# A change to a kernel

A Trainium2 kernel in raw Bass. Each change is traced through the code before it is run; then its result is given, and at the end why.

## The inputs

From the reference program:

~~~python
kernel_name = 'mk_adaln_d1_jaxref_r8_1b6c1e'
~~~

The reference program's inputs, by name, type and shape:

~~~text
L0_attn_hidden_states: float32 [2, 1024, 128]
L0_attn_W_in: float32 [512, 128]
L0_attn_W_x: float32 [40, 256]
L0_attn_W_dt: float32 [256, 8]
L0_attn_b_dt: float32 [256]
L0_attn_A_log: float32 [256, 16]
L0_attn_W_bc: float32 [32, 256]
L0_attn_W_zy: float32 [256, 256]
L0_attn_W_mix: float32 [256, 256]
L0_attn_D: float32 [256]
L0_attn_ln_gamma: float32 [256]
L0_attn_ln_beta: float32 [256]
L0_attn_W_out: float32 [128, 256]
L0_ffn_Ws1: float32 [128, 512]
L0_ffn_bs1: float32 [512]
L0_ffn_Ws2: float32 [256, 128]
L0_ffn_bs2: float32 [128]
L0_ffn_We1: float32 [12, 128, 768]
L0_ffn_be1: float32 [12, 768]
L0_ffn_We2: float32 [12, 384, 128]
L0_ffn_be2: float32 [12, 128]
L0_ffn_Wr: float32 [128, 12]
L0_ffn_br: float32 [12]
L0_c: float32 [2, 128]
L0_wmod: float32 [128, 768]
~~~

## The kernel

This version passes the check below. Parts that the changes do not touch are left out, as marked.

~~~python
import concourse.bass as bass
from concourse import mybir
from concourse.alu_op_type import AluOpType as ALU
from contextlib import ExitStack
import numpy as np
F32 = mybir.dt.float32
U32 = mybir.dt.uint32
ACT = mybir.ActivationFunctionType
AX = mybir.AxisListType
NB, L, DM = 2, 1024, 128
DI, NS, RK = 256, 16, 8
T = 256
NC = L // T
NT = T // 128
NTT = NB * NT
EV = 9
STEP = 0.99
EPS = 1e-5
NTILE = DI * NS // 128
NG = 8
UC = EV * NB
XW = DI + 2 * NS
NE, HR, HS = 12, 384, 256
TAU = 1.5
TOK = NB * T
P_BACK, P_FORTH, P_MIX, P_REP = ((1, 1), (2, 1), (4, 0), (6, 1))
A_SPLIT = (5, 6, 8, 2, 4)
PLACE = dict(zip(("D_STATS", "D_NORM", "D_UPDATE", "D_NORMS", "D_INPUTS"), (3, 4, 6, 8, 9)))
def log1p_coefficients(degree):
    k = np.arange(degree + 1)
    at = 0.5 + 0.5 * np.cos(np.pi * (k + 0.5) / (degree + 1))
    fit = np.polynomial.chebyshev.Chebyshev.fit(at, np.log1p(at) / at, degree, domain=[0, 1])
    return [float(x) for x in fit.convert(kind=np.polynomial.polynomial.Polynomial).coef]
def adaln_block_kernel(nc, hidden, WinT, WxT, Wdt9, AlogS, WbcT, WzyT, WmixT, chanT, WoutT,
                       Ws1, bs1T, Ws2, bs2T, We1, be1T, We2, be2, Wr, br, cT, wmod, consts, out):
    ctx = ExitStack()
    with ctx:
        def sb(name, shape, dt=F32):
            return ctx.enter_context(nc.sbuf_tensor(name, shape, dt))
        def ps(name, shape):
            return ctx.enter_context(nc.psum_tensor(name, shape, F32))
        def sem(name):
            return ctx.enter_context(nc.semaphore(name))
        ident = sb("ident", [128, 128])
# ... lines 45 to 54 left out
        Aneg = sb("Aneg", [128, NTILE])
# ... lines 56 to 68 left out
        X = sb("X", [128, NTT, DM])
        nx = sb("nx", [128, NTT, DM])
        hT = sb("hT", [128, TOK])
        xT = sb("xT", [128, 2, TOK])
        dlow = sb("dlow", [RK + 1, TOK])
        delta = sb("delta", [128, NTT, DI])
        xm = sb("xm", [128, NTT, XW])
        decay = sb("decay", [128, NTILE, NB, T])
# ... lines 77 to 86 left out
        Bn = sb("Bn", [128, NB, NT, NS])
        U = sb("U", [128, 4, NT, 8, 128])
        cexp = sb("cexp", [128, NT, NS, 32])
        crep = sb("crep", [128, NB, 4, T])
        hring = sb("hring", [128, 4, 4, T])
        gring = sb("gring", [128, 4, 4, T])
        yTs = sb("yTs", [128, 2, T])
        st = sb("st", [128, NTT, 6])
        mv = sb("mv", [128, NTT, 2])
        sd = sb("sd", [128, NTT])
# ... lines 97 to 100 left out
        ups = ps("ups", [128, 4, 512])
        yps = ps("yps", [128, 2, 512])
        mm = ps("mm", [128, 2, 512])
# ... lines 104 to 108 left out
        x_mm = sem("x_mm"); x_T = sem("x_T"); dl_mm = sem("dl_mm"); dl_sb = sem("dl_sb")
        dt_mm = sem("dt_mm"); xm_mm = sem("xm_mm"); xm_sb = sem("xm_sb"); dt_abs = sem("dt_abs")
        dt_exp = sem("dt_exp"); dt_relu = sem("dt_relu"); poly = sem("poly"); delta_ok = sem("delta_ok")
        drep_p = sem("drep_p"); drep_a = sem("drep_a"); dbank = sem("dbank"); decay_ok = sem("decay_ok")
        y_zero = sem("y_zero")
        mix_mm = sem("mix_mm"); bc_mm = sem("bc_mm"); bc_ok = sem("bc_ok"); m_step = sem("m_step"); bc_sd = sem("bc_sd")
        rn_ok = sem("rn_ok"); v_ok = sem("v_ok"); bn_ok = sem("bn_ok"); xd_ok = sem("xd_ok")
        cexp_ok = sem("cexp_ok"); crep_mm = sem("crep_mm"); crep_ok = sem("crep_ok")
        quarter = sem("quarter"); u_ok = sem("u_ok"); scanned = sem("scanned"); carried = sem("carried")
        g_ok = sem("g_ok"); summed = sem("summed"); y_ev = sem("y_ev"); y_t = sem("y_t")
        l_stat = sem("l_stat"); l_agg = sem("l_agg"); l_sd = sem("l_sd"); l_rs = sem("l_rs")
        l_n = sem("l_n"); n_T = sem("n_T"); gy_ok = sem("gy_ok"); y_head = sem("y_head"); y_new = sem("y_new")
# ... lines 121 to 129 left out
        f_sc = sem("f_sc"); f_t = sem("f_t"); x_out = sem("x_out"); stored = sem("stored")
        def alone(eng):
            eng.nop(nofuse=True)
        flat = decay[:, :, :, :].rearrange("p a b t -> p (a b t)")
        we1 = flat[:, 0:NE * 2 * HR].rearrange("p (e f) -> p e f", e=NE)
        o1 = NE * 2 * HR
        we2 = flat[:, o1:o1 + NE * HR].rearrange("p (e k f) -> p e k f", e=NE, k=3)
        o2 = o1 + NE * HR
        ws1 = flat[:, o2:o2 + 2 * HS]
        ws2 = flat[:, o2 + 2 * HS:o2 + 3 * HS].rearrange("p (k f) -> p k f", k=2)
        uflat = U[:, :, :, :, :].rearrange("p q t d n -> p (q t d n)")
        drep = uflat.rearrange("p (x k n d) -> p x k n d", x=8, k=8, n=4)
        hflat = hring[:, :, :, :].rearrange("p s j t -> p (s j t)")
        gflat = gring[:, :, :, :].rearrange("p s j t -> p (s j t)")
        sT = gflat[:, 0:2 * TOK].rearrange("p (k t) -> p k t", k=2)
        wmods = hflat[:, 0:6 * DM]
        dabs, dexp_, drelu, dpoly = (hflat[:, 1024 * k:1024 * (k + 1)] for k in range(4))
        NW = 14 + 2 + 2 + 2
        def geg(e):
            return hflat[:, (e % 2) * 1536:(e % 2) * 1536 + 1536].rearrange("p (k t) -> p k t", k=3)
        def actw(e):
            return gflat[:, (e % 2) * 1536:(e % 2) * 1536 + 1536].rearrange("p (k t) -> p k t", k=3)
# ... lines 152 to 164 left out
        def abank(n):
            return ups[:, n % 3, :]
        def gbank(n):
            return (ups[:, 3, :], yps[:, 0, :], yps[:, 1, :])[n % 3]
# ... lines 169 to 171 left out
            def load(dst, src, s=w_in):
                sp.dma_start(dst, src).then_inc(s, 16)
# ... lines 174 to 214 left out
        NFW = 3 + 2 * NE + 2
        @block.gpsimd
        def _(pool):
# ... lines 218 to 220 left out
            nc.gpsimd.memset(ones[:, :], 1.0).then_inc(setup_pool, 1)
            def multiply(u, b, first=False):
                for g in range(NG):
                    q = g // 2
                    if g == 0:
                        pool.wait_ge(crep_ok, u * 2 + 2)
                    pool.wait_ge(scanned, u * 16 + 2 * g + 2)
                    if not (first and g < 4):
                        pool.wait_ge(summed, u * 8 + g - 3)
                    nc.gpsimd.tensor_tensor(
                        gring[:, g % 4, :, :], hring[:, g % 4, :, :],
                        crep[:, b, q:q + 1, :].to_broadcast([128, 4, T]), ALU.mult).then_inc(g_ok, 1)
            with pool.Fori(0, NC) as c:
                pool.wait_ge(x_mid, c + 1)
                alone(pool)
                nc.gpsimd.memset(yT[:, :, :, :], 0.0).then_inc(y_zero, 1)
                pool.wait_ge(delta_ok, c + 1)
                alone(pool)
                for k in range(2):
                    nc.gpsimd.tensor_copy(
                        drep[:, k, :, :, :],
                        delta[:, k, :].rearrange("p (k o d) -> p k o d", k=8, o=1).to_broadcast([128, 8, 4, 32])
                    ).then_inc(drep_p, 1)
                multiply(c * UC, 0, first=True)
                with pool.Fori(0, EV - 1) as i:
                    u = c * UC + i * 2
# ... lines 247 to 249 left out
            with pool.Fori(0, NC) as c:
                for e in range(NE):
                    n = e + 1
                    pool.wait_ge(wb_sb, c * NE + e + 1)
                    pool.wait_ge(geglu, c * (3 * NE + 2) + 3 * e + 3)
                    if e >= 2:
                        pool.wait_ge(down, c * (NE + 1) + e - 1)
                    nc.gpsimd.tensor_tensor(
                        actw(e), geg(e),
# ... lines 259 to 261 left out
        def _(act):
            A = nc.scalar.activation
            act.wait_ge(w_in, 16 * NW)
            A(silc[:, :], silc[:, :], ACT.Silu).then_inc(silu_c, 1)
            A(Aneg[:, :], Aneg[:, :], ACT.Exp).then_inc(a_exp, 1)
            def v_times_b(vu, b, h, first=False):
                q = h // 2
                if h == 0:
                    act.wait_ge(bn_ok, vu + 1)
                    act.wait_ge(v_ok, vu + 1)
                if not first and h % 2 == 0:
                    act.wait_ge(u_ok, vu * 16 + 4 * q - 12)
                for n in (2 * (h % 2), 2 * (h % 2) + 1):
                    for tt in range(NT):
                        last = A(U[:, q, tt, :, 32 * n:32 * n + 32],
                                 v[:, b, tt, :].rearrange("p (k d) -> p k d", k=8),
                                 ACT.Copy, scale=Bn[:, b, tt, 4 * q + n:4 * q + n + 1])
                if h % 2:
                    last.then_inc(quarter, 1)
            def form(vu, b, first=False):
                act.wait_ge(bc_ok, vu + 1)
                A(sdb[:, :, :], ss[:, :, :], ACT.Sqrt).then_inc(bc_sd, 1)
                act.wait_ge(rn_ok, vu + 1)
                for tt in range(NT):
                    A(cexp[:, tt, :, :], bcs[:, tt, 1, :].rearrange("p (n o) -> p n o", o=1).to_broadcast([128, NS, 32]),
                      ACT.Copy, scale=rn[:, tt, 1:2]).then_inc(cexp_ok, 1)
                for h in range(A_SPLIT[3]):
                    v_times_b(vu, b, h, first)
                act.wait_ge(crep_mm, vu + 1)
                for k in range(2):
                    A(crep[:, b, 2 * k:2 * k + 2, :].rearrange("p q t -> p (q t)"), mm[:, k, :],
                      ACT.Copy).then_inc(crep_ok, 1)
                for h in range(A_SPLIT[3], A_SPLIT[4]):
                    v_times_b(vu, b, h, first)
            def slot(u, b, norm=True, last=False, nxt=True, first=False):
                w, o = u - 1, 1 - b
                if norm:
                    for blk in range(2):
                        act.wait_ge(summed, w * 8 + 7 + blk)
                        A(yTs[:, blk, :], yps[:, blk, 0:T], ACT.Copy).then_inc(y_ev, 1)
                for h in range(A_SPLIT[4], A_SPLIT[0]):
                    v_times_b(u, b, h, first)
                if norm:
                    act.wait_ge(l_agg, w * 2 + 2)
                    A(sd[:, 0:NT], mv[:, 0:NT, 1], ACT.Sqrt, bias=EPS).then_inc(l_sd, 1)
                for h in range(A_SPLIT[0], A_SPLIT[1]):
                    v_times_b(u, b, h, first)
                if norm:
                    evac_norm(w, o, last)
                for h in range(A_SPLIT[1], 8):
                    v_times_b(u, b, h, first)
                if nxt:
                    form(u + 1, o)
            def evac_norm(w, b, last=False):
                act.wait_ge(n_T, w + 1)
                for blk in range(2):
                    src = mm[:, 1, blk * T:(blk + 1) * T]
                    if last:
                        A(yT[:, b, blk, 1:T + 1], src, ACT.Identity, bias=chan[:, blk, 1:2],
                          scale=chan[:, blk, 0:1]).then_inc(gy_ok, 1)
                    else:
                        A(gy[:, blk, :], src, ACT.Identity, bias=damp[:, blk, 1:2],
                          scale=damp[:, blk, 0:1]).then_inc(gy_ok, 1)
            with act.Fori(0, NC) as c:
                act.wait_ge(ln1_agg, c * NTT + NTT)
                A(sd[:, :], mv[:, :, 1], ACT.Sqrt, bias=EPS).then_inc(ln1_sd, 1)
                for k in range(2):
                    act.wait_ge(x_mm, c * 2 + k + 1)
                    A(xT[:, k, :], ups[:, k, :], ACT.Copy).then_inc(x_T, 1)
                act.wait_ge(setup_pool, 1)
                act.wait_ge(dl_mm, c + 1)
                A(dlow[0:RK, :], mm[0:RK, 1, :], ACT.Copy).then_inc(dl_sb, 1)
                act.wait_ge(dt_mm, c + 1)
                A(dabs, ups[:, 2:4, :].rearrange("p k t -> p (k t)"), ACT.Abs).then_inc(dt_abs, 1)
                act.wait_ge(dt_abs, c + 1)
                A(dexp_, dabs, ACT.Exp, scale=-1.0).then_inc(dt_exp, 1)
                A(drelu, ups[:, 2:4, :].rearrange("p k t -> p (k t)"), ACT.Relu).then_inc(dt_relu, 1)
                act.wait_ge(xm_mm, c + 1)
                A(xm[:, 0:2, :], mm[:, :, 0:XW], ACT.Copy).then_inc(xm_sb, 1)
                A(xm[:, 2:4, :], yps[:, :, 0:XW], ACT.Copy).then_inc(xm_sb, 1)
                act.wait_ge(delta_ok, c + 1)
                for k in range(2, 4):
                    A(drep[:, k, :, :, :],
                      delta[:, k, :].rearrange("p (k o d) -> p k o d", k=8, o=1).to_broadcast([128, 8, 4, 32]),
                      ACT.Copy).then_inc(drep_a, 1)
                act.wait_ge(a_neg, 1)
                for k in range(8):
                    act.wait_ge(dbank, c * 8 + k + 1)
                    for q in range(4):
                        tile = (2 * q + k // 4) * 4 + k % 4
                        last = A(decay[:, tile, :, :].rearrange("p b t -> p (b t)"), ups[:, k % 4, :], ACT.Exp,
                                 scale=Aneg[:, tile:tile + 1])
                    last.then_inc(decay_ok, 1)
                form(c * UC, 0, first=True)
                slot(c * UC, 0, norm=False, first=True)
                with act.Fori(0, EV - 1) as i:
                    u = c * UC + i * 2
                    slot(u + 1, 1)
# ... lines 360 to 362 left out
                for blk in range(2):
                    act.wait_ge(summed, (w + 1) * 8 + 7 + blk)
                    A(yTs[:, blk, :], yps[:, blk, 0:T], ACT.Copy).then_inc(y_ev, 1)
                act.wait_ge(l_agg, (w + 1) * 2 + 2)
                A(sd[:, 0:NT], mv[:, 0:NT, 1], ACT.Sqrt, bias=EPS).then_inc(l_sd, 1)
                evac_norm(w + 1, 1, last=True)
                for m in range(2):
                    act.wait_ge(z_mm, c * 2 + m + 1)
                    A(sT[:, m, :], ups[:, m, :], ACT.Silu).then_inc(z_silu, 1)
            act.wait_ge(fw_in, 16 * NFW)
            with act.Fori(0, NC) as c:
# ... lines 374 to 393 left out
        def _(dve):
            V = nc.vector
# ... lines 396 to 423 left out
            for k in (1, 4):
                V.tensor_scalar(modT[:, k, :], modT[:, k, :], 1.0, None, ALU.add).then_inc(gates, 1)
            dve.wait_ge(gates, 10)
            def norms(vu, b):
                dve.wait_ge(bc_mm, vu + 1)
                V.tensor_copy(bcs[:, :, :, :].rearrange("p t k n -> p (t k n)"), mm[:, 1, 0:NT * 2 * NS]).then_inc(m_step, 1)
                dve.wait_ge(m_step, vu * 3 + 1)
                V.tensor_tensor(sq[:, :, :, :], bcs[:, :, :, :], bcs[:, :, :, :], ALU.mult).then_inc(m_step, 1)
                dve.wait_ge(m_step, vu * 3 + 2)
                V.tensor_reduce(ss[:, :, :], sq[:, :, :, :], AX.X, ALU.add).then_inc(m_step, 1)
                dve.wait_ge(m_step, vu * 3 + 3)
                V.tensor_scalar(ss[:, :, :], ss[:, :, :], EPS * EPS, None, ALU.max).then_inc(bc_ok, 1)
            def inputs(vu, b):
                row = slice(b * NT, (b + 1) * NT)
                dve.wait_ge(bc_sd, vu + 1)
                V.reciprocal(rn[:, :, :], sdb[:, :, :]).then_inc(rn_ok, 1)
                dve.wait_ge(rn_ok, vu + 1)
                V.tensor_tensor(Bn[:, b, :, :], bcs[:, :, 0, :], rn[:, :, 0:1].to_broadcast([128, NT, NS]),
                                ALU.mult).then_inc(bn_ok, 1)
                dve.wait_ge(mix_mm, vu + 1)
                V.tensor_tensor(v[:, b, :, :], mm[:, 0, :].rearrange("p (t d) -> p t d", t=NT), delta[:, row, :], ALU.mult).then_inc(v_ok, 1)
                V.tensor_tensor(xD[:, b, :, :], mm[:, 0, :].rearrange("p (t d) -> p t d", t=NT),
                                Dbc[:, :].rearrange("p (o d) -> p o d", o=1).to_broadcast([128, NT, DI]),
                                ALU.mult).then_inc(xd_ok, 1)
            def stats(w):
                dve.wait_ge(y_t, w + 1)
                for tt in range(NT):
                    V.bn_stats(st[:, tt, :], mm[:, 0, tt * DI:(tt + 1) * DI]).then_inc(l_stat, 1)
                for tt in range(NT):
                    dve.wait_ge(l_stat, w * 2 + 1 + tt)
                    alone(dve)
                    V.bn_aggr(mv[:, tt, :], st[:, tt, :]).then_inc(l_agg, 1)
            def normalise(w):
                dve.wait_ge(l_sd, w + 1)
                V.reciprocal(rs[:, 0:NT], sd[:, 0:NT]).then_inc(l_rs, 1)
                dve.wait_ge(l_rs, w + 1)
                for tt in range(NT):
                    V.tensor_scalar(nrm[:, tt, :], mm[:, 0, tt * DI:(tt + 1) * DI], mv[:, tt, 0:1], rs[:, tt:tt + 1],
                                    ALU.subtract, ALU.mult).then_inc(l_n, 1)
            def update(w, b, i, last=False):
                V.tensor_scalar(yT[:, b, :, 0], ylast[:, i + 1, b, :] if last else ylast[:, bass.ds(i + 1, 1), b, :].rearrange("p o k -> p (o k)"), 1.0, None, ALU.mult).then_inc(y_head, 1)
                dve.wait_ge(gy_ok, w * 2 + 2)
                if last:
                    dve.wait_ge(y_head, w + 1)
                    V.tensor_scalar(ylast[:, i + 1, b, :], yT[:, b, :, T], 1.0, None, ALU.mult).then_inc(y_tail, 1)
                else:
                    V.scalar_tensor_tensor(yT[:, b, :, 1:T + 1], yT[:, b, :, 1:T + 1], 1.0 - STEP, gy[:, :, :],
                                           ALU.mult, ALU.add).then_inc(y_new, 1)
            def keep(w, b, i, nth):
                dve.wait_ge(y_new, nth)
                V.tensor_scalar(ylast[:, bass.ds(i + 1, 1), b, :].rearrange("p o k -> p (o k)"), yT[:, b, :, T], 1.0, None, ALU.mult).then_inc(y_tail, 1)
            def at(**steps):
                return {PLACE[k]: f for k, f in steps.items()}
            def scans(u, b, i, static, first=False, after=None):
                def car(t0, t1):
                    if static:
                        return hcar[:, i, b, t0:t1]
                    return hcar[:, bass.ds(i, 1), b, t0:t1].rearrange("p o k -> p (o k)")
                def carry(g):
                    dve.wait_ge(scanned, u * 16 + 2 * g + 2)
                    V.tensor_scalar(car(4 * g, 4 * g + 4), hring[:, g % 4, :, T - 1], 1.0, None, ALU.mult).then_inc(carried, 1)
                for g in range(NG):
                    for k in range(2):
                        dve.wait_ge(u_ok, u * 16 + 2 * g + k + 1)
                        if k == 0 and not (first and g < 4):
                            dve.wait_ge(g_ok, u * 8 + g - 3)
                        for j in (2 * k, 2 * k + 1):
                            tile = 4 * g + j
                            last = V.tensor_tensor_scan(
                                hring[:, g % 4, j, :], decay[:, tile, b, :],
                                ups[:, (2 * g + k) % 4, (j % 2) * T:(j % 2 + 1) * T],
                                car(tile, tile + 1), ALU.mult, ALU.add)
                        last.then_inc(scanned, 1)
                        if k == 0:
                            if g >= 1:
                                carry(g - 1)
                            if after and 2 * g in after:
                                after[2 * g]()
                    if after and 2 * g + 1 in after:
                        after[2 * g + 1]()
                carry(NG - 1)
            with dve.Fori(0, NC) as c:
# ... lines 506 to 508 left out
                for k in range(NTT):
                    dve.wait_ge(ln1_stat, c * NTT + k + 1)
                    alone(dve)
                    V.bn_aggr(mv[:, k, :], st[:, k, :]).then_inc(ln1_agg, 1)
                dve.wait_ge(ln1_sd, c + 1)
                V.reciprocal(rs[:, :], sd[:, :]).then_inc(ln1_rs, 1)
                dve.wait_ge(ln1_rs, c + 1)
                for k in range(NTT):
# ... lines 517 to 523 left out
                dve.wait_ge(dt_exp, c + 1)
                V.tensor_scalar(dpoly, dexp_, coef[-1], None, ALU.mult).then_inc(poly, 1)
                for k, a in enumerate(coef[-2::-1]):
                    dve.wait_ge(poly, c * 10 + k + 1)
                    V.scalar_tensor_tensor(dpoly, dpoly, a, dexp_, ALU.add, ALU.mult).then_inc(poly, 1)
                dve.wait_ge(poly, c * 10 + 10)
                dve.wait_ge(dt_relu, c + 1)
                V.tensor_tensor(delta[:, :, :].rearrange("p k d -> p (k d)"), dpoly, drelu, ALU.add).then_inc(delta_ok, 1)
                dve.wait_ge(decay_ok, c * 8 + 8)
                norms(c * UC, 0)
                inputs(c * UC, 0)
                scans(c * UC, 0, 0, True, first=True, after=at(D_NORMS=lambda: norms(c * UC + 1, 1), D_INPUTS=lambda: inputs(c * UC + 1, 1)))
                with dve.Fori(0, EV - 1) as i:
                    u = c * UC + i * 2
                    n = c * (UC - 2) + i * 2
                    def upd(w, b, nth):
                        def go():
                            update(w, b, i)
                            keep(w, b, i, nth)
                        return go
                    scans(u + 1, 1, i, False, after=at(
                        D_STATS=lambda: stats(u), D_NORM=lambda: normalise(u), D_UPDATE=upd(u, 0, n + 1),
                        D_NORMS=lambda: norms(u + 2, 0), D_INPUTS=lambda: inputs(u + 2, 0)))
                    scans(u + 2, 0, i + 1, False, after=at(
                        D_STATS=lambda: stats(u + 1), D_NORM=lambda: normalise(u + 1), D_UPDATE=upd(u + 1, 1, n + 2),
                        D_NORMS=lambda: norms(u + 3, 1), D_INPUTS=lambda: inputs(u + 3, 1)))
                w = c * UC + UC - 2
                scans(w + 1, 1, EV - 1, True, after=at(
                    D_STATS=lambda: stats(w), D_NORM=lambda: normalise(w),
                    D_UPDATE=lambda: update(w, 0, EV - 1, last=True)))
# ... lines 554 to 632 left out
        def _(pe):
            MM = nc.tensor.matmul
            TR = nc.tensor.transpose
# ... lines 636 to 640 left out
            def mix_x(b):
                for tt in range(NT):
                    MM(mm[:, 0, tt * DI:(tt + 1) * DI], ident[:, :], xm[:, b * NT + tt, 0:DI], start=(tt == 0),
                       stop=False, skip_group_check=True)
            def mix_bc(b):
                for tt in range(NT):
                    MM(mm[:, 1, 2 * NS * tt:2 * NS * (tt + 1)], ident[:, :], xm[:, b * NT + tt, DI:XW],
                       start=(tt == 0), stop=False, skip_group_check=True)
            def mix_y(vu, b):
                for tt in range(NT):
                    for k in range(2):
                        last = MM(mm[:, 1, 2 * NS * tt:2 * NS * (tt + 1)], yT[:, b, k, 128 * tt:128 * tt + 128],
                                  wbc[:, k, :], start=False, stop=(k == 1), skip_group_check=True)
                last.then_inc(bc_mm, 1)
                for tt in range(NT):
                    for k in range(2):
                        last = MM(mm[:, 0, tt * DI:(tt + 1) * DI], yT[:, b, k, 1 + 128 * tt:129 + 128 * tt],
                                  imix[:, k, :], start=False, stop=(k == 1), skip_group_check=True)
                last.then_inc(mix_mm, 1)
            def mix(vu, b):
                mix_x(b)
                mix_bc(b)
                mix_y(vu, b)
            def rep_c(vu, b):
                pe.wait_ge(cexp_ok, vu * 2 + 2)
                pe.wait_ge(v_ok, vu + 1)
                pe.wait_ge(xd_ok, vu + 1)
                for q in range(4):
                    for tt in range(NT):
                        last = TR(mm[:, q // 2, (q % 2) * T + 128 * tt:(q % 2) * T + 128 * tt + 128],
                                  cexp[:, tt, 4 * q:4 * q + 4, :].rearrange("p n d -> p (n d)"), ident[:, :])
                last.then_inc(crep_mm, 1)
            def start_y(u, b, first=False):
                if not first:
                    pe.wait_ge(y_ev, u * 2)
                pe.wait_ge(xd_ok, u + 1)
                for blk in range(2):
                    for tt in range(NT):
                        MM(yps[:, blk, 128 * tt:128 * tt + 128], xD[:, b, tt, 128 * blk:128 * blk + 128], ident[:, :],
                           start=(tt == 0), stop=False, skip_group_check=True)
            def reduce(u, g):
                pe.wait_ge(g_ok, u * 8 + g + 1)
                for j in range(4):
                    last = MM(yps[32 * j:32 * j + 32, g % 2, 0:T], sel[:, :], gring[:, g % 4, j, :],
                              start=False, stop=(g // 2 == 3), skip_group_check=True)
                last.then_inc(summed, 1)
            def inputs(u, g, first=False):
                q, blk = g // 2, g % 2
                for k in range(2):
                    if k == 0 and blk == 0:
                        pe.wait_ge(quarter, u * 4 + q + 1)
                    if not (first and g < 2):
                        pe.wait_ge(scanned, u * 16 + 2 * g + k - 3)
                    for j in (2 * k, 2 * k + 1):
                        for tt in range(NT):
                            last = TR(ups[:, (2 * g + k) % 4, (j % 2) * T + 128 * tt:(j % 2) * T + 128 * tt + 128],
                                      U[:, q, tt, 4 * blk + j, :], ident[:, :])
                    last.then_inc(u_ok, 1)
            def back_y(w):
                pe.wait_ge(y_ev, w * 2 + 2)
                for tt in range(NT):
                    for blk in range(2):
                        last = TR(mm[:, 0, tt * DI + 128 * blk:tt * DI + 128 * blk + 128],
                                  yTs[:, blk, 128 * tt:128 * tt + 128], ident[:, :])
                last.then_inc(y_t, 1)
            def forth_n(w):
                pe.wait_ge(l_n, w * 2 + 2)
                for blk in range(2):
                    for tt in range(NT):
                        last = TR(mm[:, 1, blk * T + 128 * tt:blk * T + 128 * tt + 128],
                                  nrm[:, tt, 128 * blk:128 * blk + 128], ident[:, :])
                last.then_inc(n_T, 1)
            def slot(u, b, after, first=False, prev=True):
                for g in range(NG):
                    inputs(u, g, first)
                    for f in after.get((g, 0), ()):
                        f()
                    if g < 2:
                        if prev:
                            reduce(u - 1, 6 + g)
                    else:
                        if g == 2:
                            start_y(u, b, first)
                        reduce(u, g - 2)
                    for f in after.get((g, 1), ()):
                        f()
            with pe.Fori(0, NC) as c:
# ... lines 728 to 733 left out
                for k in range(2):
                    MM(ups[:, k, :], winT[:, 128 * k:128 * k + 128], hT[:, :], start=True, stop=True).then_inc(x_mm, 1)
                pe.wait_ge(x_T, c * 2 + 2)
                for k in range(2):
# ... lines 738 to 746 left out
                    for m in range(2):
                        last = MM(dst, xT[:, m, 128 * k:128 * k + 128], wxm[:, m, :], start=(m == 0), stop=(m == 1))
                last.then_inc(xm_mm, 1)
                pe.wait_ge(drep_p, c * 2 + 2)
                pe.wait_ge(drep_a, c * 2 + 2)
                pe.wait_ge(dt_relu, c + 1)
                for k in range(8):
                    if k >= 4:
                        pe.wait_ge(decay_ok, c * 8 + k - 3)
                    for x in range(NTT):
                        last = TR(ups[:, k % 4, 128 * x:128 * x + 128],
                                  drep[:, x, k, :, :].rearrange("p n d -> p (n d)"), ident[:, :])
                    last.then_inc(dbank, 1)
                pe.wait_ge(y_zero, c + 1)
                pe.wait_ge(xm_sb, c * 2 + 2)
                pe.wait_ge(setup_dve, 4)
                mix(c * UC, 0)
                rep_c(c * UC, 0)
                pe.wait_ge(decay_ok, c * 8 + 8)
                def mix1():
                    pe.wait_ge(crep_ok, c * UC * 2 + 2)
                    mix(c * UC + 1, 1)
                slot(c * UC, 0, {(4, 1): [mix1], P_REP: [lambda: rep_c(c * UC + 1, 1)]}, first=True, prev=False)
                with pe.Fori(0, EV - 1) as i:
                    u = c * UC + i * 2
                    n = c * (UC - 2) + i * 2
                    def chain(w, b, nth):
                        def back():
                            pe.wait_ge(crep_ok, w * 2 + 4)
                            back_y(w)
                        def forth():
                            forth_n(w)
                            mix_x(b)
                        def again():
                            pe.wait_ge(gy_ok, w * 2 + 2)
                            mix_bc(b)
                            pe.wait_ge(y_new, nth)
                            pe.wait_ge(y_head, w + 1)
                            mix_y(w + 2, b)
# ... lines 786 to 789 left out
                def back_last():
                    pe.wait_ge(crep_ok, w * 2 + 4)
                    back_y(w)
# ... lines 793 to 819 left out
            with pe.Fori(0, NC) as c:
# ... lines 821 to 836 left out
                NN = 3 * NE + 2
                def up(e):
                    for k in range(3 if e < NE else 2):
                        n = 3 * e + k
                        if n >= 3:
                            pe.wait_ge(geglu, c * NN + n - 2)
                        wa = we1[:, e, 128 * k:128 * k + 128] if e < NE else ws1[:, 128 * k:128 * k + 128]
                        wg = we1[:, e, HR + 128 * k:HR + 128 * k + 128] if e < NE else \
                            ws1[:, HS + 128 * k:HS + 128 * k + 128]
                        MM(abank(n), wa, hT[:, :], start=True, stop=True)
                        MM(gbank(n), wg, hT[:, :], start=True, stop=True).then_inc(ag_mm, 1)
# ... lines 848 to 879 left out
_SHAPE = (NB, L, DM)
def kernel(**inputs):
# ... lines 882 to 887 left out
    consts = _np.concatenate([eye, _np.tile(_np.eye(32, dtype=_np.float32), (4, 1)),
                              _np.tile(_np.arange(NE, dtype=_np.float32), (128, 1))], axis=1)
# ... lines 890 to 901 left out
    for name, x in lay.items():
        x = _np.ascontiguousarray(x)
        arrays[f"in_{name}"] = x
        args.append(nc.dram_tensor(f"in_{name}", x.shape, _mybir.dt.from_np(x.dtype), kind="ExternalInput").ap())
    args.append(nc.dram_tensor("out_0", _SHAPE, _mybir.dt.float32, kind="ExternalOutput").ap())
# ... lines 907 to 910 left out
~~~

## The check

Each version is built for the chip and then run in the instruction-level simulator with its race detector on. The run must end, and the outputs must be finite and agree with the reference within bounds. A version can fail by a data race, a semaphore race, a deadlock, NaN or inf, wrong values, a read of memory that it has not written, or a refusal by the build. The simulator fills memory that was never written with NaN and refuses most reads of bytes that still belong to an earlier tile. The race detector takes semaphore waits and drains, with what follows from them, as order. Queue order serves between TensorE's matmuls and transposes, except in the row-tile case below; on another engine it does not order a compute instruction's write after an earlier compute instruction's read, whatever the distance. It also counts as data races, when nothing orders them, two engines on one PSUM bank and 32-partition quadrant, reads included; two matmuls from different row tiles of one tiling mode into one bank and quadrant; and two Pool instructions in which different Q7 cores both read or both write the same 16 partitions, the cores being counted from each operand's start partition. A wait on an engine's compute instruction covers its earlier compute instructions. Most reads of SBUF or PSUM bytes last written under another tensor's name are refused, padding included.

## Change 1, to the kernel above

~~~diff
--- before.py
+++ after.py
@@ -23,9 +23,10 @@
 NE, HR, HS = 12, 384, 256
 TAU = 1.5
 TOK = NB * T
-P_BACK, P_FORTH, P_MIX, P_REP = ((1, 1), (2, 1), (4, 0), (6, 1))
+P_BACK, P_FORTH, P_MIX, P_REP = ((1, 1), (3, 0), (4, 0), (6, 1))
 A_SPLIT = (5, 6, 8, 2, 4)
 PLACE = dict(zip(("D_STATS", "D_NORM", "D_UPDATE", "D_NORMS", "D_INPUTS"), (3, 4, 6, 8, 9)))
+POLY_NORMS, POLY_INVERSE = 3, 7
 def log1p_coefficients(degree):
     k = np.arange(degree + 1)
     at = 0.5 + 0.5 * np.cos(np.pi * (k + 0.5) / (degree + 1))
@@ -109,12 +110,13 @@
         x_mm = sem("x_mm"); x_T = sem("x_T"); dl_mm = sem("dl_mm"); dl_sb = sem("dl_sb")
         dt_mm = sem("dt_mm"); xm_mm = sem("xm_mm"); xm_sb = sem("xm_sb"); dt_abs = sem("dt_abs")
         dt_exp = sem("dt_exp"); dt_relu = sem("dt_relu"); poly = sem("poly"); delta_ok = sem("delta_ok")
-        drep_p = sem("drep_p"); drep_a = sem("drep_a"); dbank = sem("dbank"); decay_ok = sem("decay_ok")
+        drep_d = sem("drep_d"); drep_a = sem("drep_a"); dbank = sem("dbank"); decay_ok = sem("decay_ok")
         y_zero = sem("y_zero")
         mix_mm = sem("mix_mm"); bc_mm = sem("bc_mm"); bc_ok = sem("bc_ok"); m_step = sem("m_step"); bc_sd = sem("bc_sd")
         rn_ok = sem("rn_ok"); v_ok = sem("v_ok"); bn_ok = sem("bn_ok"); xd_ok = sem("xd_ok")
         cexp_ok = sem("cexp_ok"); crep_mm = sem("crep_mm"); crep_ok = sem("crep_ok")
-        quarter = sem("quarter"); u_ok = sem("u_ok"); scanned = sem("scanned"); carried = sem("carried")
+        quarter = sem("quarter"); quarter_d = sem("quarter_d"); quarter_p = sem("quarter_p")
+        u_ok = sem("u_ok"); scanned = sem("scanned"); carried = sem("carried")
         g_ok = sem("g_ok"); summed = sem("summed"); y_ev = sem("y_ev"); y_t = sem("y_t")
         l_stat = sem("l_stat"); l_agg = sem("l_agg"); l_sd = sem("l_sd"); l_rs = sem("l_rs")
         l_n = sem("l_n"); n_T = sem("n_T"); gy_ok = sem("gy_ok"); y_head = sem("y_head"); y_new = sem("y_new")
@@ -130,6 +132,12 @@
         f_sc = sem("f_sc"); f_t = sem("f_t"); x_out = sem("x_out"); stored = sem("stored")
         def alone(eng):
             eng.nop(nofuse=True)
+        def v_b_at_once(eng, b, q, tt):
+            return eng.tensor_tensor(
+                U[:, q, tt, :, :].rearrange("p k (n d) -> p k n d", n=4),
+                v[:, b, tt, :].rearrange("p (k o d) -> p k o d", k=8, o=1).to_broadcast([128, 8, 4, 32]),
+                Bn[:, b, tt, 4 * q:4 * q + 4].rearrange("p (o n m) -> p o n m", o=1, m=1).to_broadcast([128, 8, 4, 32]),
+                ALU.mult)
         flat = decay[:, :, :, :].rearrange("p a b t -> p (a b t)")
         we1 = flat[:, 0:NE * 2 * HR].rearrange("p (e f) -> p e f", e=NE)
         o1 = NE * 2 * HR
@@ -138,9 +146,9 @@
         ws1 = flat[:, o2:o2 + 2 * HS]
         ws2 = flat[:, o2 + 2 * HS:o2 + 3 * HS].rearrange("p (k f) -> p k f", k=2)
         uflat = U[:, :, :, :, :].rearrange("p q t d n -> p (q t d n)")
-        drep = uflat.rearrange("p (x k n d) -> p x k n d", x=8, k=8, n=4)
         hflat = hring[:, :, :, :].rearrange("p s j t -> p (s j t)")
         gflat = gring[:, :, :, :].rearrange("p s j t -> p (s j t)")
+        drep = gflat.rearrange("p (x k n d) -> p x k n d", x=NTT, k=8, n=4)
         sT = gflat[:, 0:2 * TOK].rearrange("p (k t) -> p k t", k=2)
         wmods = hflat[:, 0:6 * DM]
         dabs, dexp_, drelu, dpoly = (hflat[:, 1024 * k:1024 * (k + 1)] for k in range(4))
@@ -234,13 +242,12 @@
                 pool.wait_ge(x_mid, c + 1)
                 alone(pool)
                 nc.gpsimd.memset(yT[:, :, :, :], 0.0).then_inc(y_zero, 1)
-                pool.wait_ge(delta_ok, c + 1)
-                alone(pool)
-                for k in range(2):
-                    nc.gpsimd.tensor_copy(
-                        drep[:, k, :, :, :],
-                        delta[:, k, :].rearrange("p (k o d) -> p k o d", k=8, o=1).to_broadcast([128, 8, 4, 32])
-                    ).then_inc(drep_p, 1)
+                pool.wait_ge(bn_ok, c * UC + 1)
+                pool.wait_ge(v_ok, c * UC + 1)
+                for q in (1, 2):
+                    for tt in range(NT):
+                        last = v_b_at_once(nc.gpsimd, 0, q, tt)
+                    last.then_inc(quarter_p, 1)
                 multiply(c * UC, 0, first=True)
                 with pool.Fori(0, EV - 1) as i:
                     u = c * UC + i * 2
@@ -264,12 +271,12 @@
             act.wait_ge(w_in, 16 * NW)
             A(silc[:, :], silc[:, :], ACT.Silu).then_inc(silu_c, 1)
             A(Aneg[:, :], Aneg[:, :], ACT.Exp).then_inc(a_exp, 1)
-            def v_times_b(vu, b, h, first=False):
+            def v_times_b(vu, b, h):
                 q = h // 2
                 if h == 0:
                     act.wait_ge(bn_ok, vu + 1)
                     act.wait_ge(v_ok, vu + 1)
-                if not first and h % 2 == 0:
+                if h % 2 == 0:
                     act.wait_ge(u_ok, vu * 16 + 4 * q - 12)
                 for n in (2 * (h % 2), 2 * (h % 2) + 1):
                     for tt in range(NT):
@@ -278,38 +285,48 @@
                                  ACT.Copy, scale=Bn[:, b, tt, 4 * q + n:4 * q + n + 1])
                 if h % 2:
                     last.then_inc(quarter, 1)
-            def form(vu, b, first=False):
+            def c_tiles(vu):
                 act.wait_ge(bc_ok, vu + 1)
                 A(sdb[:, :, :], ss[:, :, :], ACT.Sqrt).then_inc(bc_sd, 1)
                 act.wait_ge(rn_ok, vu + 1)
                 for tt in range(NT):
                     A(cexp[:, tt, :, :], bcs[:, tt, 1, :].rearrange("p (n o) -> p n o", o=1).to_broadcast([128, NS, 32]),
                       ACT.Copy, scale=rn[:, tt, 1:2]).then_inc(cexp_ok, 1)
-                for h in range(A_SPLIT[3]):
-                    v_times_b(vu, b, h, first)
+            def c_out(vu, b):
                 act.wait_ge(crep_mm, vu + 1)
                 for k in range(2):
                     A(crep[:, b, 2 * k:2 * k + 2, :].rearrange("p q t -> p (q t)"), mm[:, k, :],
                       ACT.Copy).then_inc(crep_ok, 1)
+            def form(vu, b):
+                c_tiles(vu)
+                for h in range(A_SPLIT[3]):
+                    v_times_b(vu, b, h)
+                c_out(vu, b)
                 for h in range(A_SPLIT[3], A_SPLIT[4]):
-                    v_times_b(vu, b, h, first)
-            def slot(u, b, norm=True, last=False, nxt=True, first=False):
+                    v_times_b(vu, b, h)
+            def decays(c, n):
+                act.wait_ge(dbank, c * 16 + n + 1)
+                k = n % 8
+                src = ups[:, n % 4, :] if n < 8 else mm[:, n % 2, :]
+                for q in ((0, 1) if n < 8 else (2, 3)):
+                    tile = (2 * q + k // 4) * 4 + k % 4
+                    last = A(decay[:, tile, :, :].rearrange("p b t -> p (b t)"), src, ACT.Exp,
+                             scale=Aneg[:, tile:tile + 1])
+                last.then_inc(decay_ok, 1)
+            def slot(u, b, last=False, nxt=True):
                 w, o = u - 1, 1 - b
-                if norm:
-                    for blk in range(2):
-                        act.wait_ge(summed, w * 8 + 7 + blk)
-                        A(yTs[:, blk, :], yps[:, blk, 0:T], ACT.Copy).then_inc(y_ev, 1)
+                for blk in range(2):
+                    act.wait_ge(summed, w * 8 + 7 + blk)
+                    A(yTs[:, blk, :], yps[:, blk, 0:T], ACT.Copy).then_inc(y_ev, 1)
                 for h in range(A_SPLIT[4], A_SPLIT[0]):
-                    v_times_b(u, b, h, first)
-                if norm:
-                    act.wait_ge(l_agg, w * 2 + 2)
-                    A(sd[:, 0:NT], mv[:, 0:NT, 1], ACT.Sqrt, bias=EPS).then_inc(l_sd, 1)
+                    v_times_b(u, b, h)
+                act.wait_ge(l_agg, w * 2 + 2)
+                A(sd[:, 0:NT], mv[:, 0:NT, 1], ACT.Sqrt, bias=EPS).then_inc(l_sd, 1)
                 for h in range(A_SPLIT[0], A_SPLIT[1]):
-                    v_times_b(u, b, h, first)
-                if norm:
-                    evac_norm(w, o, last)
+                    v_times_b(u, b, h)
+                evac_norm(w, o, last)
                 for h in range(A_SPLIT[1], 8):
-                    v_times_b(u, b, h, first)
+                    v_times_b(u, b, h)
                 if nxt:
                     form(u + 1, o)
             def evac_norm(w, b, last=False):
@@ -339,21 +356,26 @@
                 act.wait_ge(xm_mm, c + 1)
                 A(xm[:, 0:2, :], mm[:, :, 0:XW], ACT.Copy).then_inc(xm_sb, 1)
                 A(xm[:, 2:4, :], yps[:, :, 0:XW], ACT.Copy).then_inc(xm_sb, 1)
+                c_tiles(c * UC)
                 act.wait_ge(delta_ok, c + 1)
                 for k in range(2, 4):
                     A(drep[:, k, :, :, :],
                       delta[:, k, :].rearrange("p (k o d) -> p k o d", k=8, o=1).to_broadcast([128, 8, 4, 32]),
                       ACT.Copy).then_inc(drep_a, 1)
                 act.wait_ge(a_neg, 1)
-                for k in range(8):
-                    act.wait_ge(dbank, c * 8 + k + 1)
-                    for q in range(4):
-                        tile = (2 * q + k // 4) * 4 + k % 4
-                        last = A(decay[:, tile, :, :].rearrange("p b t -> p (b t)"), ups[:, k % 4, :], ACT.Exp,
-                                 scale=Aneg[:, tile:tile + 1])
-                    last.then_inc(decay_ok, 1)
-                form(c * UC, 0, first=True)
-                slot(c * UC, 0, norm=False, first=True)
+                for n in range(8):
+                    decays(c, n)
+                c_out(c * UC, 0)
+                for n in range(8, 16):
+                    decays(c, n)
+                act.wait_ge(v_ok, c * UC + 1)
+                act.wait_ge(bn_ok, c * UC + 1)
+                for n in range(4):
+                    for tt in range(NT):
+                        last = A(U[:, 3, tt, :, 32 * n:32 * n + 32], v[:, 0, tt, :].rearrange("p (k d) -> p k d", k=8),
+                                 ACT.Copy, scale=Bn[:, 0, tt, 12 + n:13 + n])
+                last.then_inc(quarter, 4)
+                form(c * UC + 1, 1)
                 with act.Fori(0, EV - 1) as i:
                     u = c * UC + i * 2
                     slot(u + 1, 1)
@@ -433,18 +455,24 @@
                 V.tensor_reduce(ss[:, :, :], sq[:, :, :, :], AX.X, ALU.add).then_inc(m_step, 1)
                 dve.wait_ge(m_step, vu * 3 + 3)
                 V.tensor_scalar(ss[:, :, :], ss[:, :, :], EPS * EPS, None, ALU.max).then_inc(bc_ok, 1)
-            def inputs(vu, b):
-                row = slice(b * NT, (b + 1) * NT)
+            def inverse(vu, b):
                 dve.wait_ge(bc_sd, vu + 1)
                 V.reciprocal(rn[:, :, :], sdb[:, :, :]).then_inc(rn_ok, 1)
                 dve.wait_ge(rn_ok, vu + 1)
                 V.tensor_tensor(Bn[:, b, :, :], bcs[:, :, 0, :], rn[:, :, 0:1].to_broadcast([128, NT, NS]),
                                 ALU.mult).then_inc(bn_ok, 1)
+            def v_in(vu, b):
+                row = slice(b * NT, (b + 1) * NT)
                 dve.wait_ge(mix_mm, vu + 1)
                 V.tensor_tensor(v[:, b, :, :], mm[:, 0, :].rearrange("p (t d) -> p t d", t=NT), delta[:, row, :], ALU.mult).then_inc(v_ok, 1)
+            def xd_in(vu, b):
                 V.tensor_tensor(xD[:, b, :, :], mm[:, 0, :].rearrange("p (t d) -> p t d", t=NT),
                                 Dbc[:, :].rearrange("p (o d) -> p o d", o=1).to_broadcast([128, NT, DI]),
                                 ALU.mult).then_inc(xd_ok, 1)
+            def inputs(vu, b):
+                inverse(vu, b)
+                v_in(vu, b)
+                xd_in(vu, b)
             def stats(w):
                 dve.wait_ge(y_t, w + 1)
                 for tt in range(NT):
@@ -474,7 +502,7 @@
                 V.tensor_scalar(ylast[:, bass.ds(i + 1, 1), b, :].rearrange("p o k -> p (o k)"), yT[:, b, :, T], 1.0, None, ALU.mult).then_inc(y_tail, 1)
             def at(**steps):
                 return {PLACE[k]: f for k, f in steps.items()}
-            def scans(u, b, i, static, first=False, after=None):
+            def scans(u, b, i, static, first=None, after=None):
                 def car(t0, t1):
                     if static:
                         return hcar[:, i, b, t0:t1]
@@ -483,9 +511,11 @@
                     dve.wait_ge(scanned, u * 16 + 2 * g + 2)
                     V.tensor_scalar(car(4 * g, 4 * g + 4), hring[:, g % 4, :, T - 1], 1.0, None, ALU.mult).then_inc(carried, 1)
                 for g in range(NG):
+                    if first is not None and g in (0, 1, 4, 5):
+                        dve.wait_ge(decay_ok, first + (4, 8, 0, 0, 12, 16)[g])
                     for k in range(2):
                         dve.wait_ge(u_ok, u * 16 + 2 * g + k + 1)
-                        if k == 0 and not (first and g < 4):
+                        if k == 0 and not (first is not None and g < 4):
                             dve.wait_ge(g_ok, u * 8 + g - 3)
                         for j in (2 * k, 2 * k + 1):
                             tile = 4 * g + j
@@ -524,15 +554,30 @@
                 dve.wait_ge(dt_exp, c + 1)
                 V.tensor_scalar(dpoly, dexp_, coef[-1], None, ALU.mult).then_inc(poly, 1)
                 for k, a in enumerate(coef[-2::-1]):
+                    if k == POLY_NORMS:
+                        norms(c * UC, 0)
+                    if k == POLY_INVERSE:
+                        inverse(c * UC, 0)
                     dve.wait_ge(poly, c * 10 + k + 1)
                     V.scalar_tensor_tensor(dpoly, dpoly, a, dexp_, ALU.add, ALU.mult).then_inc(poly, 1)
                 dve.wait_ge(poly, c * 10 + 10)
                 dve.wait_ge(dt_relu, c + 1)
                 V.tensor_tensor(delta[:, :, :].rearrange("p k d -> p (k d)"), dpoly, drelu, ALU.add).then_inc(delta_ok, 1)
-                dve.wait_ge(decay_ok, c * 8 + 8)
-                norms(c * UC, 0)
-                inputs(c * UC, 0)
-                scans(c * UC, 0, 0, True, first=True, after=at(D_NORMS=lambda: norms(c * UC + 1, 1), D_INPUTS=lambda: inputs(c * UC + 1, 1)))
+                dve.wait_ge(delta_ok, c + 1)
+                for k in range(2):
+                    V.tensor_copy(
+                        drep[:, k, :, :, :],
+                        delta[:, k, :].rearrange("p (k o d) -> p k o d", k=8, o=1).to_broadcast([128, 8, 4, 32])
+                    ).then_inc(drep_d, 1)
+                v_in(c * UC, 0)
+                dve.wait_ge(v_ok, c * UC + 1)
+                dve.wait_ge(bn_ok, c * UC + 1)
+                for tt in range(NT):
+                    last = v_b_at_once(V, 0, 0, tt)
+                last.then_inc(quarter_d, 1)
+                xd_in(c * UC, 0)
+                scans(c * UC, 0, 0, True, first=c * 16,
+                      after=at(D_NORMS=lambda: norms(c * UC + 1, 1), D_INPUTS=lambda: inputs(c * UC + 1, 1)))
                 with dve.Fori(0, EV - 1) as i:
                     u = c * UC + i * 2
                     n = c * (UC - 2) + i * 2
@@ -670,8 +715,8 @@
                         last = TR(mm[:, q // 2, (q % 2) * T + 128 * tt:(q % 2) * T + 128 * tt + 128],
                                   cexp[:, tt, 4 * q:4 * q + 4, :].rearrange("p n d -> p (n d)"), ident[:, :])
                 last.then_inc(crep_mm, 1)
-            def start_y(u, b, first=False):
-                if not first:
+            def start_y(u, b, first=None):
+                if first is None:
                     pe.wait_ge(y_ev, u * 2)
                 pe.wait_ge(xd_ok, u + 1)
                 for blk in range(2):
@@ -684,12 +729,19 @@
                     last = MM(yps[32 * j:32 * j + 32, g % 2, 0:T], sel[:, :], gring[:, g % 4, j, :],
                               start=False, stop=(g // 2 == 3), skip_group_check=True)
                 last.then_inc(summed, 1)
-            def inputs(u, g, first=False):
+            def inputs(u, g, first=None):
                 q, blk = g // 2, g % 2
                 for k in range(2):
                     if k == 0 and blk == 0:
-                        pe.wait_ge(quarter, u * 4 + q + 1)
-                    if not (first and g < 2):
+                        if first is None or q == 3:
+                            pe.wait_ge(quarter, u * 4 + q + 1)
+                        elif q == 0:
+                            pe.wait_ge(quarter_d, first + 1)
+                        else:
+                            pe.wait_ge(quarter_p, first * 2 + q)
+                    if first is not None and g < 2:
+                        pe.wait_ge(decay_ok, first * 16 + 5 + 2 * g + k)
+                    else:
                         pe.wait_ge(scanned, u * 16 + 2 * g + k - 3)
                     for j in (2 * k, 2 * k + 1):
                         for tt in range(NT):
@@ -710,7 +762,7 @@
                         last = TR(mm[:, 1, blk * T + 128 * tt:blk * T + 128 * tt + 128],
                                   nrm[:, tt, 128 * blk:128 * blk + 128], ident[:, :])
                 last.then_inc(n_T, 1)
-            def slot(u, b, after, first=False, prev=True):
+            def slot(u, b, after, first=None, prev=True):
                 for g in range(NG):
                     inputs(u, g, first)
                     for f in after.get((g, 0), ()):
@@ -747,26 +799,39 @@
                     for m in range(2):
                         last = MM(dst, xT[:, m, 128 * k:128 * k + 128], wxm[:, m, :], start=(m == 0), stop=(m == 1))
                 last.then_inc(xm_mm, 1)
-                pe.wait_ge(drep_p, c * 2 + 2)
-                pe.wait_ge(drep_a, c * 2 + 2)
-                pe.wait_ge(dt_relu, c + 1)
-                for k in range(8):
-                    if k >= 4:
-                        pe.wait_ge(decay_ok, c * 8 + k - 3)
-                    for x in range(NTT):
-                        last = TR(ups[:, k % 4, 128 * x:128 * x + 128],
-                                  drep[:, x, k, :, :].rearrange("p n d -> p (n d)"), ident[:, :])
-                    last.then_inc(dbank, 1)
                 pe.wait_ge(y_zero, c + 1)
                 pe.wait_ge(xm_sb, c * 2 + 2)
                 pe.wait_ge(setup_dve, 4)
                 mix(c * UC, 0)
+                def delta_bank(n):
+                    if n >= 8:
+                        pe.wait_ge(decay_ok, c * 16 + n - 1)
+                    elif n >= 4:
+                        pe.wait_ge(decay_ok, c * 16 + n - 3)
+                    for x in range(NTT):
+                        dst = ups[:, n % 4, 128 * x:128 * x + 128] if n < 8 else mm[:, n % 2, 128 * x:128 * x + 128]
+                        last = TR(dst, drep[:, x, n % 8, :, :].rearrange("p n d -> p (n d)"), ident[:, :])
+                    last.then_inc(dbank, 1)
+                pe.wait_ge(drep_d, c * 2 + 2)
+                pe.wait_ge(drep_a, c * 2 + 2)
+                pe.wait_ge(dt_relu, c + 1)
+                for n in range(8):
+                    delta_bank(n)
                 rep_c(c * UC, 0)
-                pe.wait_ge(decay_ok, c * 8 + 8)
+                def delta_banks(*ns):
+                    def go():
+                        for n in ns:
+                            if n == 8:
+                                pe.wait_ge(crep_ok, c * UC * 2 + 2)
+                            delta_bank(n)
+                    return go
                 def mix1():
-                    pe.wait_ge(crep_ok, c * UC * 2 + 2)
+                    pe.wait_ge(decay_ok, c * 16 + 16)
                     mix(c * UC + 1, 1)
-                slot(c * UC, 0, {(4, 1): [mix1], P_REP: [lambda: rep_c(c * UC + 1, 1)]}, first=True, prev=False)
+                slot(c * UC, 0, {(0, 0): [delta_banks(8, 9)], (0, 1): [delta_banks(10)], (1, 0): [delta_banks(11)],
+                                 (1, 1): [delta_banks(12)], (2, 0): [delta_banks(13)], (2, 1): [delta_banks(14)],
+                                 (3, 0): [delta_banks(15)], (4, 1): [mix1],
+                                 P_REP: [lambda: rep_c(c * UC + 1, 1)]}, first=c, prev=False)
                 with pe.Fori(0, EV - 1) as i:
                     u = c * UC + i * 2
                     n = c * (UC - 2) + i * 2
~~~

### Trace

1. The diff, in order.
 - Constants: `P_FORTH` goes from (2,1) to (3,0); `POLY_NORMS, POLY_INVERSE = 3, 7` are new.
 - Semaphores: `drep_p` becomes `drep_d`; `quarter_d` and `quarter_p` are new.
 - `v_b_at_once` is new: a three-operand product into `U[:, q, tt]`.
 - `drep` moves from `uflat` to `gflat`, the bytes of `gring`.
 - Pool: the two drep copies go; products for q = 1, 2 come in.
 - ACT: `form` splits into `c_tiles` and `c_out`; `decays(c, n)` runs 16 half steps, the last eight from `mm`; the first slot becomes q = 3 only.
 - DVE: `inputs` splits in three; `norms` and `inverse` sit inside the polynomial; drep copies for k = 0, 1 and the q = 0 product are added; `scans` waits on `decay_ok`.
 - PE: `mix` is earlier; 16 `delta_bank` calls, eight of them inside the first slot; new waits in `inputs`; `mix1` waits on decay 16.

2. `P_FORTH`. `forth_n` waits `l_n`, which `normalise` raises at scan step 4 (g = 2, k = 0). That scan needs u_ok of group 2, which PE raises in `inputs(u, 2)`, before (3,0). `P_MIX` at (4,0) is still later. The line that places the calls is left out, but the order back, forth, again is kept. Closed.

3. Is `v_b_at_once` legal? The output is k, n, d = 8, 4, 32, three free dimensions. `v` has steps 32, 0, 1 and `Bn` has 0, 1, 0; all three are SBUF on 128 partitions from partition 0, so Pool touches no PSUM. `Bn` and `v` are covered by `bn_ok` and `v_ok` on Pool, DVE and ACT. Closed.

4. Does `drep` fit? `gring` holds 4 x 4 x 256 = 4096 floats per partition. `drep` is NTT x 8 x 4 x 32 = 4 x 1024 = 4096. It fits exactly, and x = 0 is floats 0 to 1023, which is `gring[:, 0, :, :]`; x = 1 is slot 1, and so on. DVE writes x = 0, 1 and ACT x = 2, 3, before `drep_d` and `drep_a` let PE read. The name stays `gring`.

5. Is there a cycle in the start of a chunk? PE needs `y_zero`, `xm_sb` and `setup_dve` for `mix`. ACT raises `xm_sb` after dt_relu without needing DVE's polynomial. DVE's `norms` at k = 3 waits `bc_mm`, which PE gives. `c_tiles` waits `bc_ok`, then `inverse` waits `bc_sd`, then ACT waits `rn_ok`. DVE proceeds to delta, drep, v, q = 0 product and `xd_ok`. PE makes banks 0 to 3 freely, and banks 4 to 7 after decay_ok 1 to 4; `rep_c` needs `xd_ok`, `c_out` needs `crep_mm`. No cycle.

6. PSUM banks of the halves. Bank n = 4 waits decay_ok 1, n = 7 waits 4. `inputs(u, 0)` waits decay_ok 5 and 6 for ups banks 0 and 1, `inputs(u, 1)` 7 and 8 for banks 2 and 3. Bank 8 goes to `mm[:, 0]` after `crep_ok` 2, so ACT has finished with both mm banks. Bank 10 waits 9, bank 15 waits 14. DVE's reads of `mm[:, 0]` end before `rep_c` by `xd_ok`. `mix1` waits 16. Closed for PSUM.

7. Decay tiles. For n = 0 to 3, q = 0, 1 give tiles 0 to 3 and 8 to 11; n = 4 to 7 give 4 to 7 and 12 to 15. n = 8 to 11 give 16 to 19 and 24 to 27; n = 12 to 15 the rest. Scan waits are 4, 8, none, none, 12, 16 for g = 0 to 5, which covers every tile. Closed. `quarter` gets 4 at once from ACT, so `u * 4 + 4` holds at q = 3, and later units keep their count.

8. The moved buffer again: who next writes `gring`, and is PE finished with `drep`? Pool's `multiply(c * UC, 0, first=True)` writes `gring[:, g % 4, :, :]`. For c = 0, g = 0 it waits `crep_ok` 2 and `scanned` 2; `if not (first and g < 4)` drops the `summed` wait. There is no wait on `dbank` or on a late `decay_ok`.

9. Follow those two waits. `crep_ok` 2 comes from `c_out`, which ACT runs after `decays` 0 to 7 only. `scanned` 2 comes from DVE's scan of g = 0, after decay_ok 4 and u_ok 2. PE raises u_ok 2 in `inputs(u, 0)`, before `delta_banks(8, 9)` at (0,0). So nothing in front of Pool's first multiply implies that PE has executed banks 8 to 15.

10. Do those banks read the same bytes? `TR(dst, drep[:, x, n % 8, :, :]...)` for n = 8 reads x = 0, floats 0 to 127, for n = 15 floats 896 to 1023. Both lie in slot 0, which g = 0 of Pool overwrites in full. The read of bank 8 on PE and the write on Pool are on different engines with no semaphore from one to the other in either direction. The Trainium skill's architecture page says the engines run independently and meet only through semaphores, so this is an unordered read and write.

11. Could a later link order it? For g = 1 Pool waits scanned 4, hence u_ok 4 in `inputs(u, 1)`, which PE issues after bank 10; that protects slot 1 only from banks 8 to 10. For g = 3, u_ok 8 comes from `inputs(u, 3)`, after bank 14 but before bank 15 at (3,0). Each slot is therefore open to some bank's read, and slot 0 to banks 8 to 13.

12. The other direction is worse for values. At g = 2, `reduce(u, 0)` waits `g_ok` 1, so by then slot 0 already holds the product h times C. Bank 14 at (2,1) and bank 15 at (3,0) come after it on PE and read x = 0 from that product, on every schedule. Those half decays (tiles for k = 6, 7 with q = 2, 3) would be built from wrong delta values. An `Exp` of them may even grow large.

13. Remaining places. `U` at chunk start: Pool and DVE write q = 0 to 2 only after `v_ok` and `bn_ok`, which follow PE's `mix` and thus its previous-chunk reads of U. `form(c * UC + 1, 1)` waits u_ok 4 before rewriting q = 0. Previous-chunk `reduce` reads of gring precede PE work that DVE's delta needs. No further fault.

14. Weighing. Two consequences share one cause: `drep` now lives in `gring`, and half its reads moved into the slot in which `multiply` fills `gring`. The unordered Pool write against PE reads of banks 8 to 13 is met first and does not depend on timing for a detector that follows waits; wrong decays from banks 14 and 15 come after. The forecast is a data race.

Verdict before the run: it fails with a data race (chance of passing: 3 in 100).

### Result

The version failed with a data race.

~~~text
RaceCondition: Single-core race (core 0)
WRITE(gring) without proper synchronization with prior op READ(gring) which is PE instruction #87, but this WRITE is only synchronized with PE instructions through #86.
Prior Instruction I-2983 :  PE Matmult wait:S[decay_ok]>=R[PE_tmp_2980] out=[dt.float32@mm_set:[[1024, 128], [1, 128]]] in=[dt.float32@ident_set:[[128, 128], [1, 128]], dt.float32@gring_set:[[4096, 128], [1, 128]]] start_tensor_calc=True stop_tensor_calc=True is_transpose=True tile_size=(128, 128) tile_position=(0, 0) 
Current Instruction I-195 :  PL TensorTensor wait:S[scanned]>=R[Pool_tmp_192] out=[dt.float32@gring_set:[[4096, 128], [1, 1024]]] in=[dt.float32@hring_set:[[4096, 128], [1, 1024]], dt.float32@crep_set:[[2048, 128], [0, 4], [1, 256]]] op=AluOpType.mult  update:S[g_ok]++1
~~~

## Trying a fix

Steps 8 to 12 found it: PE instruction #87 is a transpose still reading `drep` in `gring`, and Pool's I-195 is the multiply that waits `scanned` only. Pool needs `dbank` 16, and banks 14 and 15 must precede `reduce(u, 0)`, otherwise that wait deadlocks through `g_ok`.

~~~diff
--- before.py
+++ after.py
@@ -249,4 +249,5 @@
                         last = v_b_at_once(nc.gpsimd, 0, q, tt)
                     last.then_inc(quarter_p, 1)
+                pool.wait_ge(dbank, c * 16 + 16)
                 multiply(c * UC, 0, first=True)
                 with pool.Fori(0, EV - 1) as i:
@@ -830,6 +831,5 @@
                     mix(c * UC + 1, 1)
                 slot(c * UC, 0, {(0, 0): [delta_banks(8, 9)], (0, 1): [delta_banks(10)], (1, 0): [delta_banks(11)],
-                                 (1, 1): [delta_banks(12)], (2, 0): [delta_banks(13)], (2, 1): [delta_banks(14)],
-                                 (3, 0): [delta_banks(15)], (4, 1): [mix1],
+                                 (1, 1): [delta_banks(12)], (2, 0): [delta_banks(13, 14, 15)], (4, 1): [mix1],
                                  P_REP: [lambda: rep_c(c * UC + 1, 1)]}, first=c, prev=False)
                 with pe.Fori(0, EV - 1) as i:
~~~

The `dbank` wait puts every `drep` read before Pool's first write to any `gring` slot. Bank 15 now needs only `decay_ok` 14, which ACT reaches without `g_ok`; the first four scan groups need no `g_ok` either, and `reduce(u, 0)` follows at (2,1)'s side of the slot. So no cycle is seen. The main risk is a fault hidden at the chunk boundary, where left-out lines use `sT` in the same bytes. Chance of passing: 86 in 100.

The patched version passed the check.

The run confirms that the wait and the earlier banks remove the race without a deadlock; the patched version was not run on a chip. It cures the fault: each late bank reads all four slots, so waiting for bank 15 is not excess order. Pool's first multiplies lose their overlap with banks 8 to 15. "waits `scanned` only" is false: that multiply also waits `crep_ok`. "Bank 15 now needs only `decay_ok` 14" leaves out the waits ahead of it on PE: bank 8 waits `crep_ok` 2, and `inputs(u, 2)` waits `quarter_p` 1 and `scanned` 2. None of them needs `g_ok`, and Pool raises `quarter_p` before the new wait. The `sT` risk was a guess at left-out lines.

## Why change 1 failed

The rule that decides the case is that two engines are ordered only through semaphores. It comes from the Trainium skill's architecture page, and the check counts waits and drains as order. Before the change `drep` lay in `U`, and PE made all its banks and waited `decay_ok` 8 before the first slot. A chip would compute wrong values, since banks 14 and 15 would read an overwritten slot 0.

The trace in hindsight. The forecast was right. Steps 8 to 10 decided it and hold. Recounting the tiles, the `decay_ok` thresholds, the 4096 floats and the bank order gives the same numbers. The first run settles a race between a PE read and Pool's write; the further pairs of step 11 are not reported, but follow from the printed waits. The wrong values of step 12 were not run, since the race stopped the check, but they follow from the `g_ok` wait in `reduce(u, 0)`. The patched version lacks them, because its banks all come before that wait and Pool waits for them. Step 2 rests on a left-out line for where `P_FORTH` is used, and step 13 partly on unseen lines between chunks.

To carry over. When a scratch view is moved onto another buffer and some of its reads are made later, list the first writer of that buffer in the new period and trace whether its waits reach the last of those reads.
